# A change to a kernel

A Trainium2 kernel in raw Bass. Each change is traced through the code before it is run; then its result is given, and at the end why.

## The inputs

From the reference program:

~~~python
kernel_name = 'mk_gnn_resnorm_d4_gnn_r64_2c5da3'
~~~

The reference program's inputs, by name, type and shape:

~~~text
x: float32 [50000, 160]
src: int32 [25000]
dst: int32 [25000]
edge_attr_16: float32 [25000, 16]
edge_attr_4: float32 [25000, 4]
edge_attr_8: float32 [25000, 8]
node_vec1: float32 [50000, 1]
L0_gnn_Wfc1: float32 [16, 64]
L0_gnn_Wfc2: float32 [64, 192]
L0_gnn_Wsc0: float32 [64, 64]
L0_gnn_Wsc1: float32 [32, 32]
L0_gnn_Wl1_0: float32 [64, 64]
L0_gnn_Wl1_1: float32 [32, 32]
L0_gnn_Wl2_s: float32 [96, 64]
L0_gnn_Wl2_v: float32 [96, 32]
L0_gnn_Wa: float32 [96, 1]
L1_gnn_gamma_s: float32 [64]
L1_gnn_beta_s: float32 [64]
L1_gnn_gamma_v: float32 [32]
L1_gnn_Ws_src: float32 [64, 64]
L1_gnn_Wv_src: float32 [32, 32]
L1_gnn_Ws_dst: float32 [64, 64]
L1_gnn_Wv_dst: float32 [32, 32]
L1_gnn_W_rbf: float32 [16, 224]
L1_gnn_W_alpha: float32 [96, 64]
L1_gnn_alpha_dot: float32 [1, 4, 16]
L1_gnn_Ws_val: float32 [96, 64]
L1_gnn_Wv_val: float32 [128, 32]
L1_gnn_Wg: float32 [64, 32]
L1_gnn_w2_ss: float32 [64]
L1_gnn_w2_sv: float32 [64]
L1_gnn_w2_vs: float32 [32]
L1_gnn_w2_vv0: float32 [32]
L1_gnn_w2_vv1: float32 [32]
L1_gnn_Ws_vlin: float32 [96, 64]
L1_gnn_Wv_vlin: float32 [128, 32]
L1_gnn_Wps: float32 [64, 64]
L1_gnn_Wpv: float32 [32, 32]
L2_gnn_W1_s: float32 [64, 64]
L2_gnn_W1_v: float32 [32, 32]
L2_gnn_fc_w1: float32 [8, 64]
L2_gnn_fc_b1: float32 [64]
L2_gnn_fc_w2: float32 [64, 192]
L2_gnn_fc_b2: float32 [192]
L2_gnn_W2_s: float32 [96, 96]
L2_gnn_W2_v: float32 [96, 32]
L2_gnn_Wsc_s: float32 [64, 96]
L2_gnn_Wsc_v: float32 [32, 32]
L3_gnn_sc_w0: float32 [64, 64]
L3_gnn_sc_w1: float32 [32, 32]
L3_gnn_lin1_w0: float32 [64, 64]
L3_gnn_lin1_w1: float32 [32, 32]
L3_gnn_fc_w1: float32 [8, 64]
L3_gnn_fc_w2: float32 [64, 192]
L3_gnn_lin2_w0: float32 [96, 64]
L3_gnn_lin2_w1: float32 [96, 32]
L3_gnn_lin3_w: float32 [96, 1]
~~~

## The kernel

This version passes the check below. Parts that the changes do not touch are left out, as marked.

~~~python
import concourse.bass as bass
from concourse import mybir
from contextlib import ExitStack
import math
N = 50000
E = 25000
D = 160
CS, CV = 64, 32
TILE = 128
T = 4
GE = TILE * T
NG = -(-E // GE)
NG += NG % 2
EP = NG * GE
NC = -(-N // GE)
AW = 192
NB = 8
# ... lines 18 to 21 left out
i32 = mybir.dt.int32
# ... lines 23 to 27 left out
CONV = {
    0: dict(S=66, K=16, silu=1 / 4, scale=dict(E1=R8, E2=R32, F1=1.0, W1=R8, W2=R8, A1=R96, A2=R96 * R3,
                                            B1=R96, B2=R96, CN=1.0, SS=R8, SV=R32)),
    2: dict(S=96, K=8, silu=1.0, scale=dict(E1=R8, E2=R32, F1=1.0, W1=1.0, W2=1.0, A1=2 * R96,
                                          A2=2 * R96 * R3, B1=2 * R96, B2=2 * R96, SS=R8, SV=R32)),
    3: dict(S=65, K=8, silu=8 ** -0.5, scale=dict(E1=R8, E2=R32, F1=1.0, W1=R8, W2=R8, A1=R96 / 4,
                                                 A2=R96 * R3 / 4, B1=R96 / 4, B2=R96 / 4, SS=R8, SV=R32)),
}
MAGIC = 1.5 * 2 ** 23
SM = dict(b1=0, b2=1, gamma_s=3, gamma_v=4, beta=5, ss=6, sv=7, vs=8, vv0=9, vv1=10)
NSMALL = 11
R2 = 2 ** -0.5
ATT = dict(MS=(1.0, "gamma_s"), M1=(1.0, "gamma_v"), M2=(1.0, "gamma_v"),
           B1=(1.0, None), B2=(1.0, None), C=(1.0, None), D=(1.0, None), F=(1.0, None), G=(1.0, None),
           A1=(1.0, None), A2=(R3, None),
# ... lines 43 to 47 left out
ORDER = [("NT0", 6, 2, "nt_copied", 3, 1), ("NT1", 4, 2, "nt_copied", 3, 2), ("NT2", 0, 2, "nt_copied", 3, 3),
# ... lines 49 to 57 left out
SELF = {0: 64, 2: 96, 3: 64}
# ... lines 59 to 61 left out
SUM = {0: 4, 1: 3, 2: 6, 3: 5}
BLOCKS = [(layer, name) for layer in CONV for name in CONV[layer]["scale"]]
EDGE_BLOCKS = [b for b in BLOCKS if b[1] not in ("SS", "SV")]
def live(s, lag, count):
    return 0 <= s - lag < count if isinstance(s, int) else True
def steps(eng, count, body, lead=6, lag=3):
    for s in range(lead):
        body(s, s % 2)
    with eng.Fori(lead, count - 1, 2) as s:
        body(s, 0)
        body(s + 1, 1)
    for s in range(count, count + lag):
        body(s, s % 2)
def gnn_kernel(nc, t, out, layers=4):
    ctx = ExitStack()
    with ctx:
        def sb(name, shape, dt=fp32, scope=ctx):
            return scope.enter_context(nc.sbuf_tensor(name, shape, dt))
        def sems(prefix, names):
            return {n: ctx.enter_context(nc.semaphore(f"{prefix}_{n}")) for n in names.split()}
        x_table = [t["x"]] + [nc.dram_tensor(f"x_layer{l}", (N, D), fp32).ap() for l in (1, 2, 3)] + [out]
        if layers < 4:
            x_table[layers] = out
        agg_table = nc.dram_tensor("aggregates", (N, AW), fp32).ap()
        rden_d = nc.dram_tensor("reciprocal_denominators", (4, GE), fp32).ap()
        weights = sb("weights", [128, len(EDGE_BLOCKS), 128])
# ... lines 88 to 93 stand in the diff
        head_col = sb("layer1_head_columns", [128, 2])
        center = sb("centering", [128, 128])
        bias = sb("layer1_biases", [128, 1])
# ... lines 97 to 99 left out
        src_i = sb("src_index", [128, EP // TILE], i32)
        dst_i = sb("dst_index", [128, EP // TILE], i32)
        last_i = sb("last_index", [128, EP // TILE], i32)
# ... lines 103 to 105 left out
        goes_on = sb("segment_goes_on", [128, EP], u8)
        def V(name):
            return wl1[:, ATT_BLOCKS.index(name), :]
        def X(name):
            return head_w[:, HEAD.index(name), :]
# ... lines 111 to 118 stand in the diff
        sum_s = sb("running_scalars", [96, 2, GE])
        sum_v = sb("running_vectors", [96, 2, GE])
        agg_out = sb("agg_out", [128, 2, T, AW])
# ... lines 122 to 154 left out
        with ExitStack() as part:
            row_i = sb("dst_rows", [128, 2, GE + 1], i32, scope=part)
            attr_t = sb("edge_attr_rows", [16, 2, GE], scope=part)
            y_rows = sb("sh_rows", [96, 2, GE], scope=part)
            scaled = sb("scaled_x", [128, 2, T, 256], scope=part)
# ... lines 160 to 166 stand in the diff
            x_in = sb("x_chunk", [128, NB, T, D + 1], scope=part)
            agg_in = sb("agg_chunk", [128, NB, T, AW], scope=part)
# ... lines 169 to 187 left out
        psum = ctx.enter_context(nc.psum_tensor("psum", [128, 8, GE], fp32))
        def bank(b, rows=128):
# ... lines 190 to 197 stand in the diff
                                "gate_t gated gather0 gather1 gt_mm hs_mm hv_mm hx_s hx_v leaky m_copied maxed ms_mm "
                                "mv_mm neg nt nt_copied o_s o_v prods qy r_mm rden rec rec_out rows0 rows1 rstd "
                                "scan_s scan_v scatter0 scatter1 square squares step sums th val variance vv_mm vy w_mm "
                                "yq0 yq1 ys0 ys1 z")
        node_sems = sems("node", "act aggr agg_scaled agg_x applied eps feat gated half load0 load1 load2 load3 load4 load5 load6 load7 mid "
                                 "neg_mean res rstd shift stats store0 store1 store2 store3 tail transposed trig turn u_mm "
                                 "u_scaled xt_copied")
        NODE = {l: node_sems for l in range(4)}
        def edge_counts(l):
# ... lines 207 to 213 stand in the diff
        def chunks_of(b, bufs):
            return len(range(b, NC, bufs))
        def node_counts(l):
# ... lines 217 to 221 left out
            if l == 1:
                n.update(tail=0, transposed=0, xt_copied=0, u_mm=0)
# ... lines 224 to 231 left out
        def begin(l):
            base.clear()
            for group, counts in ((conv_sems, edge_counts), (node_sems, node_counts)):
                for name, sem in group.items():
                    base[sem.name] = sum(counts(k).get(name, 0) for k in range(l))
        def wait(eng, sem, value):
            if not isinstance(value, int) or value > 0:
                eng.wait_ge(sem, value + base.get(sem.name, 0))
        def at(sem, value):
            return value + base.get(sem.name, 0)
        def held(eng, value, sem=None):
            eng.lower_val(value + (base.get(sem.name, 0) if sem is not None else 0))
            return value
        block = ctx.enter_context(nc.Block())
        def apart(eng):
            eng.wait_ge(P["consts"], 3)
        def apart_from(eng, value):
            held(eng, value)
            apart(eng)
        def setup_sync(eng):
            first = 0
            for layer in CONV:
                n = sum(b[0] == layer for b in EDGE_BLOCKS)
                at_block = BLOCKS.index((layer, "E1")) * 128
                eng.dma_start(weights[:, first:first + n, :].rearrange("p b c -> p (b c)"),
# ... lines 257 to 262 stand in the diff
                return w1[rows, ATT_BLOCKS.index(name), :]
            lower, upper = slice(0, 64), slice(64, 128)
            eng.wait_ge(P["weights_in"], 64)
# ... lines 266 to 268 left out
            for k in range(2):
                cols = slice(32 * k, 32 * k + 32)
                for to, rows, name, of in (("Q1", lower, "US", upper), ("HD", slice(0, 96), "HD", slice(0, 96))):
                    eng.dma_start(X(to)[rows, cols].rearrange("p (h c) -> p h c", h=4),
# ... lines 273 to 279 left out
            for rows in (lower, upper):
                eng.dma_start(head_col[rows, :], t["small"][upper, SM["ss"]:SM["sv"] + 1]).then_inc(P["head_in"], 16)
            eng.wait_ge(P["self_zeroed"], 2)
            for k, (layer, ns) in enumerate(SELF.items()):
                ss, sv = BLOCKS.index((layer, "SS")) * 128, BLOCKS.index((layer, "SV")) * 128
                eng.dma_start(self_w[0:64, k, 0:ns], t["weights"][0:64, ss:ss + ns]).then_inc(P["self_in"], 16)
                eng.dma_start(self_w[64:128, k, ns:ns + 96], t["weights"][0:64, sv:sv + 96]).then_inc(P["self_in"], 16)
                for b in range(T):
                    eng.dma_start(tail_w[32 * b:32 * b + 32, k, 96 * (b % 2):96 * (b % 2) + 96],
                                  t["weights"][64:96, sv:sv + 96]).then_inc(P["self_in"], 16)
            eng.dma_start(src_i[:, :], t["src"]).then_inc(P["idx_in"], 16)
            eng.dma_start(dst_i[:, :], t["dst"]).then_inc(P["idx_in"], 16)
            eng.dma_start(last_i[:, :], t["dst_next"]).then_inc(P["idx_in"], 16)
# ... lines 293 to 303 left out
        def setup_tensor(eng):
            eng.wait_ge(P["weights_in"], 64)
# ... lines 306 to 310 left out
            eng.matmul(bank(1)[:, 0:128], center[:, :], V("MS"), start=True, stop=True).then_inc(P["centered"], 1)
        def setup_gpsimd(eng):
# ... lines 313 to 319 left out
            for half in (0, 64):
                eng.memset(center[half:half + 64, half:half + 64], -1.0 / 64).then_inc(P["centering"], 1)
                eng.wait_ge(P["centering"], 2 + half // 64)
            eng.memset(self_w[:, :, :], 0.0).then_inc(P["self_zeroed"], 1)
            eng.memset(tail_w[:, :, :], 0.0).then_inc(P["self_zeroed"], 1)
            eng.memset(agg_out[:, :, :, :], 0.0).then_inc(P["zeroed"], 1)
# ... lines 326 to 328 left out
        def setup_scalar(eng):
            eng.wait_ge(P["zeroed"], 1)
            zeros = agg_out[:, :, :, :].rearrange("p a t c -> p (a t c)")
            rows = 8 * TILE
            for c in range(N // rows):
                eng.dma_start(agg_table[c * rows:(c + 1) * rows, :].rearrange("(p j) c -> p (j c)", p=128),
                              zeros).then_inc(P["table_zeroed"], 16)
            left = N - N // rows * rows
            eng.dma_start(agg_table[N - left:N, :].rearrange("(p j) c -> p (j c)", j=8), zeros[0:left // 8, :])\
               .then_inc(P["table_zeroed"], 16)
# ... lines 339 to 344 stand in the diff
                if scale != 1.0:
                    eng.tensor_scalar(W(layer, name), W(layer, name), scale, None, ALU.mult).then_inc(P["scaled"], 1)
# ... lines 347 to 349 left out
            for name, (scale, col) in ATT.items():
                if col:
                    eng.tensor_scalar(V(name), V(name), scale, small[:, SM[col]:SM[col] + 1], ALU.mult, ALU.mult)\
                       .then_inc(P["scaled1"], 1)
                elif scale != 1.0:
                    eng.tensor_scalar(V(name), V(name), scale, None, ALU.mult).then_inc(P["scaled1"], 1)
# ... lines 356 to 362 left out
            eng.tensor_scalar(X("HD"), X("HD"), 0.5 * R3, small[:, SM["vv0"]:SM["vv0"] + 1], ALU.mult, ALU.mult)\
# ... lines 364 to 366 left out
                eng.tensor_copy(X("AD")[0:64, 32 * m:32 * m + 32].rearrange("p (h c) -> p h c", h=4),
                                V("US")[0:64, 64:68].unsqueeze(2).to_broadcast([64, 4, 8])).then_inc(P["head_ready"], 1)
# ... lines 369 to 375 stand in the diff
                   .then_inc(P["self_ready"], 1)
                eng.tensor_scalar(self_w[:, k, ns:ns + 96], self_w[:, k, ns:ns + 96], R32, None, ALU.mult)\
# ... lines 378 to 380 left out
            eng.tensor_tensor(same, last_i[:, :], dst_i[:, :], ALU.is_equal).then_inc(P["eq"], 1)
            eng.wait_ge(P["eq"], 1)
            eng.scalar_tensor_tensor(out=last_i[:, :], in0=same, scalar=BIG, in1=dst_i[:, :],
                                     op0=ALU.mult, op1=ALU.add).then_inc(P["last"], 1)
            eng.wait_ge(P["last"], 1)
            eng.tensor_scalar(dst_i[:, :], dst_i[:, :], float(N - 1), None, ALU.min).then_inc(P["clamp"], 1)
            def row(s, par):
                if live(s, 0, NG):
                    sem = P["rows_in1"] if par else P["rows_in0"]
                    wait(eng, sem, (s - par) * 8 + 16)
                    eng.tensor_tensor(goes_on[:, bass.ds(s * GE, GE)], row_i[:, par, 1:GE + 1], row_i[:, par, 0:GE],
                                      ALU.is_equal).then_inc(P["rows_done"], 1)
            steps(eng, NG, row, lag=0)
# ... lines 394 to 400 stand in the diff
            if l:
# ... lines 402 to 416 stand in the diff
            if l == 0:
                eng.wait_ge(P["idx_in"], 48)
            else:
# ... lines 420 to 461 stand in the diff
            rows_s = C["S"]
# ... lines 463 to 470 stand in the diff
                    wait(eng, S["transposed"], g - 1)
                    if l == 0:
                        eng.wait_ge(S["ya"], at(S["ya"], g + 1))
                    for b in range(T):
# ... lines 475 to 501 stand in the diff
                    r = psum[:, R0:R0 + 2, :].rearrange("p a (b c) -> p (a b) c", c=256)
                    rows = agg_out[:, par]
                    eng.activation(rows[:, :, 0:ns], r[:, :, 0:ns], ACT.Copy)
                    if l == 3:
                        eng.activation(rows[:, :, D:D + 1], r[:, :, 64:65], ACT.Copy)
# ... lines 507 to 513 stand in the diff
            rows_s = C["S"]
            if l == 0:
                eng.wait_ge(P["scaled"], n_scaled)
                eng.wait_ge(P["ident"], 1)
                eng.wait_ge(P["consts"], 3)
            def step(s, par):
                if live(s, 1, NG):
                    g, q = s - 1, 1 - par
# ... lines 522 to 568 stand in the diff
            if l == 0:
                eng.wait_ge(P["cols_in"], 16)
# ... lines 571 to 573 left out
            def step(s, par):
                if live(s, 0, NG):
                    g = s
                    tiles = bass.ds(g * T, T)
                    wait(eng, S["gather1"] if par else S["gather0"], (g - par) * 32 + 64)
                    if l == 0:
                        a = gathered[:, par, :, D:D + 1]
                        eng.tensor_copy(a_src[:, tiles].unsqueeze(2), a).then_inc(S["aprod"], 1)
                        eng.tensor_tensor(ya_col[:, tiles, :], y_col[:, tiles, :], a.to_broadcast([128, T, 4]), ALU.mult)\
                           .then_inc(S["ya"], 1)
                        eng.wait_ge(S["aprod"], at(S["aprod"], g + 1))
                        eng.wait_ge(S["ya"], at(S["ya"], g + 1))
                    wait(eng, S["transposed"], g - 1)
                    if l == 2:
                        eng.tensor_copy(scaled[:, par, :, 0:64], gathered[:, par, :, 0:64]).then_inc(S["xa"], 1)
                    else:
                        eng.tensor_tensor(scaled[:, par, :, 0:64], gathered[:, par, :, 0:64],
                                          a_src[:, tiles].unsqueeze(2).to_broadcast([128, T, 64]), ALU.mult)\
                           .then_inc(S["xa"], 1)
                    prod4 = xq_prod[:, :, :].rearrange("p t (u m) -> p t u m", m=3)
                    wait(eng, S["xq"], g)
                    eng.tensor_tensor(prod4, gathered[:, par, :, 64:D].rearrange("p t (u m) -> p t u m", m=3),
                                      y[:, tiles, 1:4].unsqueeze(2).to_broadcast([128, T, CV, 3]), ALU.mult)\
                       .then_inc(S["aprod_v"], 1)
                    eng.wait_ge(S["aprod_v"], at(S["aprod_v"], g + 1))
# ... lines 599 to 630 stand in the diff
                    if isinstance(g, int) and g == 0:
                        eng.wait_ge(P["table_zeroed"], table_zeroed)
                    r = psum[:, R0:R0 + 2, :].rearrange("p a (b c) -> p (a b) c", c=256)
                    f = fact[:, par]
                    eng.reciprocal(f[:, 0, :].unsqueeze(2), r[:, :, 65:66]).then_inc(S["fact"], 1)
                    eng.wait_ge(S["fact"], at(S["fact"], 3 * g + 1))
                    eng.tensor_tensor(f[:, 1, :].unsqueeze(2), r[:, :, 64:65], f[:, 0, :].unsqueeze(2), ALU.mult)\
                       .then_inc(S["fact"], 1)
                    eng.wait_ge(S["fact"], at(S["fact"], 3 * g + 2))
                    eng.tensor_tensor(f[:, 2, :], f[:, 1, :], f[:, 0, :], ALU.mult).then_inc(S["fact"], 1)
                    eng.wait_ge(S["fact"], at(S["fact"], 3 * g + 3))
                    rows = agg_out[:, par]
                    eng.tensor_tensor(rows[:, :, 0:64], r[:, :, 0:64],
                                      f[:, 2, :].unsqueeze(2).to_broadcast([128, T, 64]), ALU.mult)
                    eng.tensor_tensor(rows[:, :, 64:D].rearrange("p t (v m) -> p t v m", m=3),
# ... lines 646 to 652 stand in the diff
            for back in range(len(ORDER)):
                for k in reversed([k for k in users if back or k < n]):
                    _, _, lag, sem, per, upto = ORDER[k]
                    g = s - back - lag
                    if live(s - back, lag, NG):
                        apart_from(eng, g * per + upto)
                        wait(eng, EDGE[1][sem], g * per + upto)
                        return
                if isinstance(s, int) and back > s:
# ... lines 662 to 666 left out
        def attn_sync(eng):
            S = EDGE[1]
            stored(eng, 0)
            def step(s, par):
                if live(s, 0, NG):
                    cols = bass.ds(s * GE, GE)
# ... lines 673 to 699 left out
                if live(s, 1, NG):
                    g, q = s - 1, 1 - par
                    cols = bass.ds(g * GE, GE)
# ... lines 703 to 714 left out
        def attn_gpsimd(eng):
# ... lines 716 to 718 left out
            for s in range(NG + 7):
                par = s % 2
                if live(s, 2, NG):
                    a = s - 2
                    eng.wait_ge(S["rows1"] if par else S["rows0"], (a - par) * 16 + 32)
                    wait(eng, S["w_mm"], 6 * a)
# ... lines 725 to 730 left out
                if live(s, 0, NG):
                    wait(eng, S["applied"], s - 1)
                    wait(eng, S["applied_v"], s - 1)
                    for b in range(T):
                        col = s * T + b
                        for rows, idx in ((gathered, src_i), (gathered_d, dst_i)):
                            eng.indirect_dma_start(rows[:, par, b, 0:D], None, x_table[1][:, :],
                                                   bass.IndirectOffsetOnAxis(idx[:, col:col + 1], 0))\
                               .then_inc(S["gather1"] if par else S["gather0"], 16)
# ... lines 740 to 747 left out
                if live(s, 6, NG):
                    g = s - 6
                    sem = S["scatter1"] if par else S["scatter0"]
                    eng.wait_ge(S["agg"], g + 1)
                    for b in range(T):
                        col = g * T + b
                        eng.indirect_dma_start(agg_table[:, :], bass.IndirectOffsetOnAxis(last_i[:, col:col + 1], 0),
                                               agg_out[:, par, b, :], None, bounds_check=N - 1, oob_is_err=False)\
                           .then_inc(sem, 16)
        def attn_scalar(eng):
            S = EDGE[1]
            eng.wait_ge(P["bias"], 1)
            def step(s, par):
                if live(s, 2, NG):
                    g = s - 2
                    wait(eng, S["mv_mm"], g)
                    for k, rows in enumerate((128, 96, 96)):
                        eng.wait_ge(S["nt"], at(S["nt"], 3 * g + k + 1))
                        eng.activation(nt[0:rows, k, :], pbank(f"NT{k}", rows), ACT.Copy).then_inc(S["nt_copied"], 1)
                if live(s, 5, NG):
                    g, q = s - 5, 1 - par
                    eng.wait_ge(S["r_mm"], at(S["r_mm"], g + 1))
                    wait(eng, S["scatter1"] if q else S["scatter0"], (g - q) * 32)
                    rows = agg_out[:, q]
                    eng.activation(rows[:, :, 0:64], pbank("R0")[:, 0:256].rearrange("p (t c) -> p t c", c=64), ACT.Copy)
                    eng.activation(rows[:, :, 64:D].rearrange("p t (v m) -> p t v m", m=3),
                                   pbank("R1")[:, 0:384].rearrange("p (t m v) -> p t v m", t=T, m=3), ACT.Copy)\
                       .then_inc(S["agg"], 1)
# ... lines 776 to 829 left out
        def attn_tensor(eng):
            S = EDGE[1]
            eng.wait_ge(P["head_ready"], 8)
            def step(s, par):
                A, B, C = live(s, 2, NG), live(s, 3, NG), live(s, 4, NG)
# ... lines 835 to 911 left out
        def attn_vector(eng):
# ... lines 913 to 915 left out
            def step(s, par):
# ... lines 917 to 923 left out
                if live(s, 4, NG):
                    g = s - 4
                    first = isinstance(g, int) and g == 0
# ... lines 927 to 1038 left out
                    eng.tensor_tensor(dec[:, :], dec[:, :], a_max[:, 1:GE + 1], ALU.subtract).then_inc(S["step"], 1)
# ... lines 1040 to 1049 left out
        def node_steps(eng, body):
            lead = 2 * NB + (NC - 1) % NB
# ... lines 1052 to 1061 left out
        def node_sync(eng, l):
            S = NODE[l]
            def step(s, par):
                if live(s, 0, NC):
                    c = s
                    sem = S[f"load{par}"]
                    held(eng, c - NB + 1, S["res"])
                    apart(eng)
                    wait(eng, S["res"], c - NB + 1)
                    rows = bass.ds(chunk(c), GE)
                    if l == 0:
                        eng.dma_start(x_in[:, par, :, :].rearrange("p j c -> p (j c)"),
                                      x_table[0][rows, :].rearrange("(p j) c -> p (j c)", j=T)).then_inc(sem, 16)
                    else:
                        eng.dma_start(x_in[:, par, :, 0:D], x_table[l][rows, :].rearrange("(p j) c -> p j c", j=T))\
                           .then_inc(sem, 16)
                    eng.dma_start(agg_in[:, par, :, 0:agg_cols[l]],
                                  agg_table[rows, 0:agg_cols[l]].rearrange("(p j) c -> p j c", j=T)).then_inc(sem, 16)
                lag = SUM[l] + 4
                if live(s, lag, NC):
                    c, b = s - lag, (par - lag) % RB
                    held(eng, c + 1, S["applied"])
                    apart(eng)
                    eng.wait_ge(S["applied"], at(S["applied"], c + 1))
                    if isinstance(c, int) and c == NC - 1:
                        wait(eng, S[f"store{(NC - 2) % RB}"], 16 * chunks_of((NC - 2) % RB, RB))
                    eng.dma_start(x_table[l + 1][bass.ds(chunk(c), GE), :].rearrange("(p j) c -> p (j c)", j=T),
                                  y_out[:, b, :, :].rearrange("p j c -> p (j c)")).then_inc(S[f"store{b}"], 16)
# ... lines 1090 to 1093 left out
        def node_tensor(eng, l):
# ... lines 1095 to 1100 left out
            def step(s, par):
                if live(s, TURN, NC):
                    c, buf, q = s - TURN, (par - TURN) % NB, (par - TURN) % 2
                    value = held(eng, loaded(l, c, buf), S[f"load{buf}"])
                    before = held(eng, c - 1, S["xt_copied"])
                    apart(eng)
                    eng.wait_ge(S[f"load{buf}"], at(S[f"load{buf}"], value))
                    wait(eng, S["xt_copied"], before)
                    for b in range(T):
                        eng.transpose(psum[:, 2 * q, b * 128:b * 128 + 128], x_in[:, buf, b, 0:128], ident[:, :])
                    eng.wait_ge(S["tail"], at(S["tail"], c + 1))
                    eng.transpose(psum[:, 2 * q + 1, 0:128], x_tail[:, q, :], ident[:, :])\
                       .then_inc(S["transposed"], 1)
                if live(s, mm, NC):
                    c, q, k4 = s - mm, (par - mm) % 2, (par - mm) % 4
                    eng.wait_ge(S["xt_copied"], at(S["xt_copied"], c + 1))
                    wait(eng, S["mid"] if l == 2 else S["u_scaled"], c - 1)
                    for half in range(2):
                        o = psum[:, 4 + 2 * q + half, :].rearrange("p (b c) -> p b c", b=2)
                        for b in range(2):
                            eng.matmul(o[:, b, 0:ns + 96], x_t[:, k4, (2 * half + b) * 128:(2 * half + b) * 128 + 128],
                                       self_w[:, k, 0:ns + 96], start=b == 0, stop=False)
                    for half in range(2):
                        o = psum[:, 4 + 2 * q + half, :].rearrange("p (b c) -> p b c", b=2)
                        rows = slice(64 * half, 64 * half + 64)
                        op = eng.matmul(o[:, :, ns:ns + 96], x_t[rows, k4, T * 128:],
                                        tail_w[rows, k, :].rearrange("p (b c) -> p b c", b=2),
                                        start=False, stop=True)
                    op.then_inc(S["u_mm"], 1)
            node_steps(eng, step)
        def node_scalar(eng, l):
            S = NODE[l]
            def step(s, par):
                if l == 2 and live(s, SUM[l] - 1, NC):
                    lag = SUM[l] - 1
                    c, q = s - lag, (par - lag) % 2
                    eng.wait_ge(S["mid"], at(S["mid"], c + 1))
                    wait(eng, S["gated"], c - 1)
                    wait(eng, S["res"], c - 1)
                    eng.activation(gate[:, q, :, :], mid[:, q, :, 64:96], ACT.Silu).then_inc(S["act"], 1)
                    eng.activation(feat[:, q, :, 0:64], mid[:, q, :, 0:64], ACT.Silu).then_inc(S["feat"], 1)
                if l == 3 and live(s, TURN + 1, NC):
                    c, q = s - TURN - 1, (par - TURN - 1) % 2
                    eng.wait_ge(S["turn"], at(S["turn"], 4 * c + 4))
                    wait(eng, S["half"], c - 1)
                    eng.activation(trig[:, q], turn[:, q], ACT.Sin, scale=6.283185).then_inc(S["trig"], 1)
                lag = SUM[l] + 3
                if live(s, lag, NC):
                    c, buf = s - lag, (par - lag) % RB
                    eng.wait_ge(S["shift"], at(S["shift"], c + 1))
                    wait(eng, S[f"store{buf}"], (c - buf) * (16 // RB))
                    for b in range(T):
                        op = eng.activation(y_out[:, buf, b, :], res[:, buf, b, :], ACT.Identity,
                                            bias=shift[:, buf, b:b + 1], scale=rstd[:, buf, b:b + 1])
                    op.then_inc(S["applied"], 1)
                if l != 1 and live(s, TURN - 1, NC):
                    c, buf, q = s - TURN + 1, (par - TURN + 1) % NB, (par - TURN + 1) % 2
                    wait(eng, S[f"load{buf}"], loaded(l, c, buf))
                    wait(eng, S["transposed"], c - 1)
                    eng.activation(x_tail[:, q, :].rearrange("p (t c) -> p t c", t=T), x_in[:, buf, :, 128:D], ACT.Copy)\
                       .then_inc(S["tail"], 1)
                if l != 1 and live(s, TURN, NC):
                    c, q, k4 = s - TURN, (par - TURN) % 2, (par - TURN) % 4
                    eng.wait_ge(S["transposed"], at(S["transposed"], c + 1))
                    wait(eng, S["u_mm"], c - 3)
                    eng.activation(x_t[:, k4, :],
                                   psum[:, 2 * q:2 * q + 2, :].rearrange("p a c -> p (a c)")[:, 0:(T + 1) * TILE], ACT.Copy)\
                       .then_inc(S["xt_copied"], 1)
            node_steps(eng, step)
        def node_gpsimd(eng, l):
            S = NODE[l]
            agg_lag = {0: 3, 3: 4}.get(l, 0)
            def step(s, par):
# ... lines 1174 to 1195 left out
                if l == 2 and live(s, SUM[l] - 1, NC):
                    lag = SUM[l] - 1
# ... lines 1198 to 1204 left out
                lag = SUM[l] + 2
# ... lines 1206 to 1223 left out
        def node_vector(eng, l):
# ... lines 1225 to 1258 left out
            def step(s, par):
# ... lines 1260 to 1271 left out
                lag = SUM[l] + 1
# ... lines 1273 to 1362 left out
def packed_weights(w):
# ... lines 1364 to 1373 left out
    for layer, n in names.items():
# ... lines 1375 to 1377 left out
        fc2, ws, wv = g["fc2"], g["s"], g["v"]
# ... lines 1379 to 1408 left out
def packed_weights_1(w):
# ... lines 1410 to 1423 left out
    for m in range(3):
        put("M1")[m:96:3, 32 * m:32 * m + 32] = g["Wv_src"]
        put("M2")[m:96:3, 32 * m:32 * m + 32] = g["Wv_dst"]
        cols = slice(32 * m, 32 * m + 32)
# ... lines 1428 to 1460 left out
def kernel(**inputs):
# ... lines 1462 to 1480 left out
    small = np.zeros((128, NSMALL), np.float32)
    small[0:64, SM["b1"]] = w["L2_gnn_fc_b1"]
    b2 = w["L2_gnn_fc_b2"]
# ... lines 1484 to 1500 left out
    sh_big = np.repeat(sh[[0, 0, 0, 1, 2, 3, 2, 3, 1, 3, 1, 2]], 32, axis=0)
# ... lines 1502 to 1524 left out
~~~

## The check

Each version is built for the chip and then run in the instruction-level simulator with its race detector on. The run must end, and the outputs must be finite and agree with the reference within bounds. A version can fail by a data race, a semaphore race, a deadlock, NaN or inf, wrong values, a read of memory that it has not written, or a refusal by the build. The simulator fills memory that was never written with NaN and refuses most reads of bytes that still belong to an earlier tile.

## Change 1, to the kernel above

~~~diff
--- before.py
+++ after.py
@@ -88,6 +88,7 @@
         wl1 = sb("weights_layer1", [128, NW1, 128])
         small = sb("small_columns", [128, NSMALL])
         ident = sb("identity", [128, 128])
+        b1_col = sb("hidden_bias", [128, 2])
         self_w = sb("self_weights", [128, len(SELF), 192])
         tail_w = sb("self_weights_tail", [128, len(SELF), 192])
         head_w = sb("layer1_head_weights", [128, len(HEAD), 128])
@@ -111,8 +112,6 @@
         def W(layer, name):
             return weights[:, EDGE_BLOCKS.index((layer, name)), :]
         gathered = sb("gathered", [128, 2, T, D + 1])
-        idx_src = sb("gather_index", [128, 2, T], i32)
-        idx_last = sb("scatter_index", [128, 2, T], i32)
         vec_y = sb("vector_times_y", [96, GE])
         vec_m = sb("vector_message", [96, GE])
         fact = sb("mean_and_alpha", [128, 2, 3, T])
@@ -160,7 +159,7 @@
             xq_prod = sb("x1_times_y", [128, T, 96], scope=part)
             xt1 = sb("scaled_x_T1", [128, GE], scope=part)
             xt2 = sb("scaled_x_T2", [128, GE], scope=part)
-            hid = sb("hidden", [64, GE], scope=part)
+            hid = sb("hidden", [128, GE], scope=part)
             w_sb = sb("edge_weights", [128, 2, GE], scope=part)
             prod = sb("products", [128, 2, GE], scope=part)
         with ExitStack() as part:
@@ -190,8 +189,8 @@
             return psum[0:rows, b, :]
         P = sems("setup", "attr_in beta bias clamp cols_in consts eq ident ident0 idx_in last rows_done rows_in0 "
                           "rows_in1 scaled scaled1 attr_2 centered centering head_in head_ready head_zeroed self_in self_ready self_zeroed small_in table_zeroed weights_in zeroed")
-        conv_sems = sems("edge", "agg aprod aprod_v attr0 attr1 back e_mm fact gather0 gather1 hidden hidden_mm "
-                                 "index index_used products proj scan_s scan_v scatter0 scatter1 transposed vec_m "
+        conv_sems = sems("edge", "agg aprod aprod_v attr0 attr1 sh0 sh1 back e_mm fact gather0 gather1 hidden hidden_mm "
+                                 "products proj scan_s scan_v scatter0 scatter1 transposed vec_m "
                                  "vec_y w_copied w_mm xa xq xs_act xt_copied ya")
         EDGE = {0: conv_sems, 2: conv_sems, 3: conv_sems}
         EDGE[1] = sems("edge1", "a_less_max ad_mm agg applied applied_v av_mm carried carry decay den den_e den_t eps ex "
@@ -207,7 +206,7 @@
             if l == 1:
                 return {}
             n = {name: NG for name in conv_sems}
-            n.update(gather0=32 * NG, gather1=32 * NG, scatter0=32 * NG, scatter1=32 * NG, attr0=16 * NG, attr1=16 * NG)
+            n.update(gather0=32 * NG, gather1=32 * NG, scatter0=32 * NG, scatter1=32 * NG, attr0=8 * NG, attr1=8 * NG, sh0=8 * NG, sh1=8 * NG)
             if l:
                 n.update(ya=0, aprod=0, fact=0)
             return n
@@ -257,6 +256,13 @@
                               t["weights"][:, at_block:at_block + n * 128]).then_inc(P["weights_in"], 16)
                 first += n
             eng.dma_start(wl1[:, :, :].rearrange("p b c -> p (b c)"), t["weights1"]).then_inc(P["weights_in"], 16)
+            eng.wait_ge(P["weights_in"], 64)
+            for layer in CONV:
+                fc1, fc2 = BLOCKS.index((layer, "F1")) * 128, BLOCKS.index((layer, "W2")) * 128
+                eng.dma_start(W(layer, "F1")[0:16, 64:128], t["weights"][0:16, fc1:fc1 + 64]).then_inc(P["self_in"], 16)
+                eng.dma_start(W(layer, "W2")[64:128, :], t["weights"][0:64, fc2:fc2 + 128]).then_inc(P["self_in"], 16)
+            for half in (0, 64):
+                eng.dma_start(b1_col[half:half + 64, :], t["small"][0:64, SM["b1"]:SM["b1"] + 2]).then_inc(P["self_in"], 16)
             eng.dma_start(small[:, :], t["small"]).then_inc(P["small_in"], 16)
             w1 = t["weights1"].rearrange("p (b c) -> p b c", c=128)
             def block(name, rows):
@@ -339,6 +345,7 @@
         table_zeroed = 16 * (N // (8 * TILE) + 1)
         def setup_vector(eng):
             eng.wait_ge(P["weights_in"], 64)
+            eng.wait_ge(P["self_in"], 16 * (T + 2) * len(SELF) + 128)
             n = 0
             for layer, name in EDGE_BLOCKS:
                 scale = CONV[layer]["scale"][name]
@@ -369,7 +376,6 @@
             eng.wait_ge(P["centered"], 1)
             eng.tensor_copy(V("MS"), bank(1)[:, 0:128]).then_inc(P["head_ready"], 1)
             eng.tensor_copy(bias[:, 0:1], bank(0)[:, 0:1]).then_inc(P["bias"], 1)
-            eng.wait_ge(P["self_in"], 16 * (T + 2) * len(SELF))
             eng.tensor_scalar(tail_w[:, :, :], tail_w[:, :, :], R32, None, ALU.mult).then_inc(P["self_ready"], 1)
             for k, ns in enumerate(SELF.values()):
                 eng.tensor_scalar(self_w[:, k, 0:ns], self_w[:, k, 0:ns], R8, None, ALU.mult)\
@@ -394,7 +400,9 @@
         n_scaled1 = sum(v != (1.0, None) for v in ATT.values())
         n_scaled = sum(CONV[l]["scale"][b] != 1.0 for l, b in EDGE_BLOCKS)
         TA, TB, H, OS, OV2, OV3, E1, E2 = range(8)
-        W1, W2, R0 = TA, TB, OS
+        W1, W2, R0 = OS, OV2, E1
+        def steps_c(eng, body):
+            steps(eng, NG, body, lead=6, lag=6)
         def edge_sync(eng, l):
             S = EDGE[l]
             K = CONV[l]["K"]
@@ -402,15 +410,17 @@
                 stored(eng, l - 1)
             def step(s, par):
                 if live(s, 0, NG):
-                    held(eng, s - 1, S["hidden_mm"])
-                    held(eng, s - 1, S["vec_y"])
-                    apart(eng)
+                    apart_from(eng, held(eng, s - 1, S["hidden_mm"]))
                     wait(eng, S["hidden_mm"], s - 1)
-                    wait(eng, S["vec_y"], s - 1)
-                    sem = S["attr1"] if par else S["attr0"]
-                    eng.dma_start(attr_t[0:K, par, :], t[f"attr{K}"][:, bass.ds(s * GE, GE)]).then_inc(sem, 16)
-                    eng.dma_start(y_rows[:, par, :], t["sh_big"][96:192, bass.ds(s * GE, GE)]).then_inc(sem, 16)
-            steps(eng, NG, step, lag=0)
+                    eng.dma_start(attr_t[0:K, par, :], t[f"attr{K}"][:, bass.ds(s * GE, GE)])\
+                       .then_inc(S["attr1"] if par else S["attr0"], 16)
+                if live(s, 2, NG):
+                    g = s - 2
+                    apart_from(eng, held(eng, g - 1, S["vec_y"]))
+                    wait(eng, S["vec_y"], g - 1)
+                    eng.dma_start(y_rows[:, par, :], t["sh_big"][96:192, bass.ds(g * GE, GE)])\
+                       .then_inc(S["sh1"] if par else S["sh0"], 16)
+            steps(eng, NG, step, lag=2)
         def edge_gpsimd(eng, l):
             S = EDGE[l]
             width = D + 1 if l == 0 else D
@@ -420,42 +430,27 @@
                 stored(eng, l - 1)
             if l == 0:
                 eng.wait_ge(P["last"], 1)
-            def step(s, par):
-                held(eng, N - 1)
+            for s in range(NG + 6):
+                par = s % 2
                 if live(s, 0, NG):
-                    g = s
-                    read = held(eng, (g - par) * 32, S["gather0"])
-                    now, before = held(eng, g + 1, S["index"]), held(eng, g - 1, S["xs_act"])
-                    apart(eng)
-                    wait(eng, S["gather1"] if par else S["gather0"], read)
-                    eng.tensor_copy(idx_src[:, par, :], src_i[:, bass.ds(g * T, T)]).then_inc(S["index"], 1)
-                    apart(eng)
-                    wait(eng, S["xs_act"], before)
-                    wait(eng, S["xq"], before)
-                    wait(eng, S["xa"], before)
-                    eng.wait_ge(S["index"], at(S["index"], now))
+                    wait(eng, S["xs_act"], s - 1)
+                    wait(eng, S["xq"], s - 1)
+                    wait(eng, S["xa"], s - 1)
                     for b in range(T):
+                        col = s * T + b
                         eng.indirect_dma_start(gathered[:, par, b, 0:width], None, x_table[l][:, :],
-                                               bass.IndirectOffsetOnAxis(idx_src[:, par, b:b + 1], 0))\
+                                               bass.IndirectOffsetOnAxis(src_i[:, col:col + 1], 0))\
                            .then_inc(S["gather1"] if par else S["gather0"], 16)
-                if live(s, 3, NG):
-                    g = s - 3
-                    q = 1 - par
-                    sem = S["scatter1"] if q else S["scatter0"]
-                    if isinstance(g, int) and g == 0 and l == 0:
+                if live(s, 6, NG):
+                    g = s - 6
+                    if g == 0 and l == 0:
                         eng.wait_ge(P["table_zeroed"], table_zeroed)
-                    read, now = held(eng, (g - q) * 32, sem), held(eng, g + 1, S["agg"])
-                    apart(eng)
-                    wait(eng, sem, read)
-                    eng.tensor_copy(idx_last[:, q, :], last_i[:, bass.ds(g * T, T)]).then_inc(S["index_used"], 1)
-                    apart(eng)
-                    eng.wait_ge(S["index_used"], at(S["index_used"], now))
-                    eng.wait_ge(S["agg"], at(S["agg"], now))
+                    wait(eng, S["agg"], g + 1)
                     for b in range(T):
-                        eng.indirect_dma_start(agg_table[:, :], bass.IndirectOffsetOnAxis(idx_last[:, q, b:b + 1], 0),
-                                               agg_out[:, q, b, :], None, bounds_check=N - 1, oob_is_err=False)\
-                           .then_inc(sem, 16)
-            steps(eng, NG, step)
+                        col = g * T + b
+                        eng.indirect_dma_start(agg_table[:, :], bass.IndirectOffsetOnAxis(last_i[:, col:col + 1], 0),
+                                               agg_out[:, par, b, :], None, bounds_check=N - 1, oob_is_err=False)\
+                           .then_inc(S["scatter1"] if par else S["scatter0"], 16)
         def edge_scalar(eng, l):
             S = EDGE[l]
             C = CONV[l]
@@ -463,8 +458,32 @@
             ns = {0: 64, 2: 96, 3: 64}[l]
             y = y_col if l == 2 else ya_col
             if l == 2:
+                eng.wait_ge(P["self_in"], 16 * (T + 2) * len(SELF) + 128)
                 eng.wait_ge(P["small_in"], 16)
             def step(s, par):
+                if live(s, 1, NG):
+                    g = s - 1
+                    eng.wait_ge(S["transposed"], at(S["transposed"], g + 1))
+                    wait(eng, S["e_mm"], g)
+                    eng.activation(xt1[:, :], bank(TA), ACT.Copy)
+                    eng.activation(xt2[:, :], bank(TB), ACT.Copy).then_inc(S["xt_copied"], 1)
+                if live(s, 2, NG):
+                    g = s - 2
+                    eng.wait_ge(S["w_mm"], at(S["w_mm"], g + 1))
+                    wait(eng, S["products"], g)
+                    for k, b in enumerate((W1, W2)):
+                        if l == 2:
+                            op = eng.activation(w_sb[:, k, :], bank(b), ACT.Identity,
+                                                bias=small[:, SM["b2"] + k:SM["b2"] + k + 1])
+                        else:
+                            op = eng.activation(w_sb[:, k, :], bank(b), ACT.Copy)
+                    op.then_inc(S["w_copied"], 1)
+                if live(s, 1, NG):
+                    g = s - 1
+                    eng.wait_ge(S["hidden_mm"], at(S["hidden_mm"], g + 1))
+                    wait(eng, S["w_mm"], g)
+                    bias = b1_col[:, 0:1] if l == 2 else 0.0
+                    eng.activation(hid[:, :], bank(H), ACT.Silu, bias=bias, scale=C["silu"]).then_inc(S["hidden"], 1)
                 if live(s, 0, NG):
                     g = s
                     wait(eng, S["gather1"] if par else S["gather0"], (g - par) * 32 + 64)
@@ -475,27 +494,8 @@
                         op = eng.activation(scaled[:, par, b, 64:224], gathered[:, par, b, 0:D], ACT.Copy,
                                             scale=y[:, bass.ds(g * T + b, 1), 0:1].rearrange("p t c -> p (t c)"))
                     op.then_inc(S["xs_act"], 1)
-                if live(s, 1, NG):
-                    g = s - 1
-                    eng.wait_ge(S["transposed"], at(S["transposed"], g + 1))
-                    wait(eng, S["e_mm"], g)
-                    eng.activation(xt1[:, :], bank(TA), ACT.Copy)
-                    eng.activation(xt2[:, :], bank(TB), ACT.Copy).then_inc(S["xt_copied"], 1)
-                    eng.wait_ge(S["hidden_mm"], at(S["hidden_mm"], g + 1))
-                    wait(eng, S["w_mm"], g)
-                    bias = small[0:64, SM["b1"]:SM["b1"] + 1] if l == 2 else 0.0
-                    eng.activation(hid[:, :], bank(H, 64), ACT.Silu, bias=bias, scale=C["silu"]).then_inc(S["hidden"], 1)
-                    eng.wait_ge(S["w_mm"], at(S["w_mm"], g + 1))
-                    wait(eng, S["products"], g)
-                    for k, b in enumerate((W1, W2)):
-                        if l == 2:
-                            op = eng.activation(w_sb[:, k, :], bank(b), ACT.Identity,
-                                                bias=small[:, SM["b2"] + k:SM["b2"] + k + 1])
-                        else:
-                            op = eng.activation(w_sb[:, k, :], bank(b), ACT.Copy)
-                    op.then_inc(S["w_copied"], 1)
-                if live(s, 2, NG) and l:
-                    g = s - 2
+                if live(s, 4, NG) and l:
+                    g = s - 4
                     eng.wait_ge(S["back"], at(S["back"], g + 1))
                     sem = S["scatter1"] if par else S["scatter0"]
                     wait(eng, sem, (g - par) * 32)
@@ -507,7 +507,7 @@
                     op = eng.activation(rows[:, :, ns:ns + 96].rearrange("p t (v m) -> p t v m", m=3),
                                         r[:, :, 128:224].rearrange("p t (m v) -> p t v m", m=3), ACT.Copy)
                     op.then_inc(S["agg"], 1)
-            steps(eng, NG, step)
+            steps_c(eng, step)
         def edge_tensor(eng, l):
             S = EDGE[l]
             C = CONV[l]
@@ -522,47 +522,52 @@
                     eng.wait_ge(S["xs_act"], at(S["xs_act"], g + 1))
                     eng.wait_ge(S["xq"], at(S["xq"], g + 1))
                     eng.wait_ge(S["xa"], at(S["xa"], g + 1))
-                    wait(eng, S["w_copied"], g)
+                    wait(eng, S["xt_copied"], g)
                     for b in range(T):
                         eng.transpose(psum[:, TA, b * 128:b * 128 + 128], scaled[:, q, b, 0:128], ident[:, :])
                         op = eng.transpose(psum[:, TB, b * 128:b * 128 + 128], scaled[:, q, b, 128:256], ident[:, :])
                     op.then_inc(S["transposed"], 1)
-                    wait(eng, S["attr1"] if q else S["attr0"], (g - q) * 16 + 32)
+                    wait(eng, S["attr1"] if q else S["attr0"], (g - q) * 8 + 16)
                     wait(eng, S["hidden"], g)
-                    eng.matmul(bank(H, 64), W(l, "F1")[0:C["K"], 0:64], attr_t[0:C["K"], q, :], start=True, stop=True)\
+                    eng.matmul(bank(H), W(l, "F1")[0:C["K"], :], attr_t[0:C["K"], q, :], start=True, stop=True)\
                        .then_inc(S["hidden_mm"], 1)
                 if live(s, 2, NG):
                     g = s - 2
+                    eng.wait_ge(S["hidden"], at(S["hidden"], g + 1))
+                    wait(eng, S["scan_s"], g - 1)
+                    wait(eng, S["vec_y"], g - 1)
+                    eng.matmul(bank(W1), W(l, "W1")[0:64, :], hid[0:64, :], start=True, stop=True)
+                    eng.matmul(bank(W2), W(l, "W2")[64:128, :], hid[64:128, :], start=True, stop=True)\
+                       .then_inc(S["w_mm"], 1)
+                    eng.wait_ge(S["xt_copied"], at(S["xt_copied"], g + 1))
+                    wait(eng, S["products"], g)
+                    wait(eng, S["agg"], g - 2)
+                    eng.matmul(bank(E1), W(l, "E1"), xt1[:, :], start=True, stop=True)
+                    eng.matmul(bank(E2), W(l, "E2"), xt2[:, :], start=True, stop=True).then_inc(S["e_mm"], 1)
+                if live(s, 3, NG):
+                    g = s - 3
                     eng.wait_ge(S["products"], at(S["products"], g + 1))
                     wait(eng, S["vec_m"], g)
                     eng.matmul(bank(OV3, 96), W(l, "B2")[:, 0:96], prod[:, 1, :], start=True, stop=True)
-                    wait(eng, S["agg"], g)
-                    eng.matmul(bank(OS, rows_s), W(l, "A1")[:, 0:rows_s], prod[:, 0, :], start=True, stop=False)
+                    wait(eng, S["w_copied"], min(g + 2, NG) if isinstance(g, int) else g + 2)
+                    eng.matmul(bank(OS, rows_s), W(l, "A1")[64:128, 0:rows_s], prod[64:128, 0, :], start=True, stop=False)
+                    eng.matmul(bank(OV2, 96), W(l, "B1")[0:64, 0:96], prod[0:64, 0, :], start=True, stop=True)
                     if l == 0:
                         eng.matmul(bank(OS, rows_s), W(l, "CN")[0:1, 0:rows_s], ones_row[:, :], start=False, stop=False)
-                    eng.matmul(bank(OS, rows_s), W(l, "A2")[:, 0:rows_s], prod[:, 1, :], start=False, stop=True)
-                    eng.matmul(bank(OV2, 96), W(l, "B1")[:, 0:96], prod[:, 0, :], start=True, stop=True)\
+                    eng.matmul(bank(OS, rows_s), W(l, "A2")[:, 0:rows_s], prod[:, 1, :], start=False, stop=True)\
                        .then_inc(S["proj"], 1)
-                if live(s, 1, NG):
-                    g = s - 1
-                    eng.wait_ge(S["hidden"], at(S["hidden"], g + 1))
-                    eng.wait_ge(S["xt_copied"], at(S["xt_copied"], g + 1))
-                    eng.matmul(bank(W1), W(l, "W1")[0:64, :], hid[:, :], start=True, stop=True)
-                    eng.matmul(bank(W2), W(l, "W2")[0:64, :], hid[:, :], start=True, stop=True).then_inc(S["w_mm"], 1)
-                    wait(eng, S["products"], g)
-                    eng.matmul(bank(E1), W(l, "E1"), xt1[:, :], start=True, stop=True)
-                    eng.matmul(bank(E2), W(l, "E2"), xt2[:, :], start=True, stop=True).then_inc(S["e_mm"], 1)
-                if live(s, 2, NG):
-                    g = s - 2
+                if live(s, 4, NG):
+                    g = s - 4
                     eng.wait_ge(S["scan_s"], at(S["scan_s"], g + 1))
                     eng.wait_ge(S["scan_v"], at(S["scan_v"], g + 1))
+                    eng.wait_ge(S["products"], at(S["products"], min(g + 3, NG) if isinstance(g, int) else g + 3))
                     for b in range(T):
                         o = psum[:, R0 + b // 2, (b % 2) * 256:(b % 2) * 256 + 256]
                         eng.transpose(o[:, 0:rows_s], sum_s[0:rows_s, par, b * 128:b * 128 + 128],
                                       ident[0:rows_s, 0:rows_s])
                         op = eng.transpose(o[:, 128:224], sum_v[:, par, b * 128:b * 128 + 128], ident[0:96, 0:96])
                     op.then_inc(S["back"], 1)
-            steps(eng, NG, step)
+            steps_c(eng, step)
         def edge_vector(eng, l):
             S = EDGE[l]
             rows_s = CONV[l]["S"]
@@ -599,32 +604,32 @@
                     eng.tensor_reduce(scaled[:, par, :, 224:256], prod4, AX.X, ALU.add).then_inc(S["xq"], 1)
                 if live(s, 2, NG):
                     g = s - 2
+                    eng.wait_ge(S["w_copied"], at(S["w_copied"], g + 1))
+                    eng.wait_ge(S["e_mm"], at(S["e_mm"], g + 1))
+                    wait(eng, S["proj"], g)
+                    eng.tensor_tensor(prod[:, 0, :], w_sb[:, 0, :], bank(E1), ALU.mult)
+                    eng.tensor_tensor(prod[:, 1, :], w_sb[:, 1, :], bank(E2), ALU.mult).then_inc(S["products"], 1)
+                if live(s, 3, NG):
+                    g, q = s - 3, 1 - par
                     cols = bass.ds(g * GE, GE)
                     eng.wait_ge(S["proj"], at(S["proj"], g + 1))
-                    wait(eng, S["attr1"] if par else S["attr0"], (g - par) * 16 + 32)
-                    eng.tensor_tensor(vec_y[:, :], bank(OV2, 96), y_rows[:, par, :], ALU.mult).then_inc(S["vec_y"], 1)
+                    wait(eng, S["sh1"] if q else S["sh0"], (g - q) * 8 + 16)
+                    eng.tensor_tensor(vec_y[:, :], bank(OV2, 96), y_rows[:, q, :], ALU.mult).then_inc(S["vec_y"], 1)
                     wait(eng, S["back"], g - 1)
                     first = isinstance(g, int) and g == 0
                     wait(eng, S["scan_s"], g)
-                    eng.tensor_tensor_scan(sum_s[0:rows_s, par, :], goes_on[0:rows_s, cols], bank(OS, rows_s),
-                                           0.0 if first else sum_s[0:rows_s, 1 - par, GE - 1:GE],
+                    eng.tensor_tensor_scan(sum_s[0:rows_s, q, :], goes_on[0:rows_s, cols], bank(OS, rows_s),
+                                           0.0 if first else sum_s[0:rows_s, par, GE - 1:GE],
                                            ALU.mult, ALU.add).then_inc(S["scan_s"], 1)
                     eng.wait_ge(S["vec_y"], at(S["vec_y"], g + 1))
                     wait(eng, S["scan_v"], g)
                     eng.tensor_tensor(vec_m[:, :], vec_y[:, :], bank(OV3, 96), ALU.add).then_inc(S["vec_m"], 1)
                     eng.wait_ge(S["vec_m"], at(S["vec_m"], g + 1))
-                    eng.tensor_tensor_scan(sum_v[:, par, :], goes_on[0:96, cols], vec_m[:, :],
-                                           0.0 if first else sum_v[:, 1 - par, GE - 1:GE],
+                    eng.tensor_tensor_scan(sum_v[:, q, :], goes_on[0:96, cols], vec_m[:, :],
+                                           0.0 if first else sum_v[:, par, GE - 1:GE],
                                            ALU.mult, ALU.add).then_inc(S["scan_v"], 1)
-                if live(s, 1, NG):
-                    g = s - 1
-                    eng.wait_ge(S["w_copied"], at(S["w_copied"], g + 1))
-                    eng.wait_ge(S["e_mm"], at(S["e_mm"], g + 1))
-                    wait(eng, S["proj"], g)
-                    eng.tensor_tensor(prod[:, 0, :], w_sb[:, 0, :], bank(E1), ALU.mult)
-                    eng.tensor_tensor(prod[:, 1, :], w_sb[:, 1, :], bank(E2), ALU.mult).then_inc(S["products"], 1)
-                if live(s, 2, NG) and l == 0:
-                    g = s - 2
+                if live(s, 4, NG) and l == 0:
+                    g = s - 4
                     eng.wait_ge(S["back"], at(S["back"], g + 1))
                     sem = S["scatter1"] if par else S["scatter0"]
                     wait(eng, sem, (g - par) * 32)
@@ -646,7 +651,7 @@
                                       r[:, :, 128:224].rearrange("p t (m v) -> p t v m", m=3),
                                       f[:, 2, :].unsqueeze(2).unsqueeze(3).to_broadcast([128, T, CV, 3]), ALU.mult)\
                        .then_inc(S["agg"], 1)
-            steps(eng, NG, step)
+            steps_c(eng, step)
         def bank_free(eng, s, name):
             n = NAMES.index(name)
             users = [k for k in range(len(ORDER)) if ORDER[k][1] == ORDER[n][1]]
~~~

### Trace

1. The diff, hunk by hunk.
 - SBUF: `b1_col` [128, 2] is added. `idx_src` and `idx_last` are dropped. `hid` goes from 64 to 128 partitions.
 - Semaphores: `sh0` and `sh1` are added, `index` and `index_used` are dropped. The totals of attr and sh become `8 * NG`.
 - `setup_sync`: eight new DMAs on `self_in` fill `F1[0:16, 64:128]`, `W2[64:128]` and `b1_col`. `setup_vector` moves its `self_in` wait to the front.
 - Banks: W1 and W2 move from TA, TB (0, 1) to OS, OV2 (3, 4). R0 moves from OS to E1, so it covers banks 6 and 7. `steps_c` has lag 6.
 - `edge_sync`: y rows load two steps later. `edge_gpsimd`: unrolled loop, direct indices, scatter at lag 6.
 - `edge_scalar`: reordered, with `agg` at lag 4.
 - `edge_tensor`: W/E at lag 2, proj at lag 3, back at lag 4, A1/B1 split by rows.
 - `edge_vector`: products at lag 2, scans at lag 3, layer 0 `agg` at lag 4.

2. Setup counts. The old total is 16·6·3 = 288. The new DMAs number 3·2 + 2 = 8, hence +128, which the wait states. The overlays follow `eng.wait_ge(P["weights_in"], 64)`, the four loads (three layers and `wl1`). The scaling in `setup_vector` follows all of them. `edge_tensor` waits for `scaled` in layer 0, so the overlay is ordered before the matmuls, unscaled blocks included. `b1_col` is read only in layer 2, behind the same `self_in` total. The printed part of the sync path to these DMAs waits for `self_zeroed`, which gpsimd posts; lines 266-268 and 273-279 are not printed.

3. Operand shapes. F1 gives 128 output rows from K = 16 or 8, so `hid` holds two copies. W1 reads `hid[0:64]`, and W2 reads `hid[64:128]` with `W2[64:128]`, so partitions match. They go to banks 3 and 4. The Trainium skill's PSUM page warns about different row tiles writing one bank at once. A1 (rows 64:128) and CN (row 0) both write OS in layer 0, but B1 on rows 0:64 stands between them, occupies CN's rows and was issued after A1. Matmuls start and complete in program order, as the TensorE page says, so CN follows the end of A1. Whether A1 rows 0:64 and B1 rows 64:128 are zero depends on packing lines not printed.

4. Loads. NG is 49 raised to 50. `steps` runs 0..5, pairs 6..49, then the tail. One parity sees 25 loads of 16, or 400 = 8·50. For g = 3, q = 1 the wait is 2·8 + 16 = 32, the second odd load. For y rows g = s − 2 keeps parity `par`, and the reader at s − 3 uses q = 1 − par, the parity of its g. Lag 2 covers s = 51, g = 49. Overwriting attr waits for `hidden_mm` ≥ s − 1, group s − 2. y rows wait for `vec_y` ≥ g − 1, group g − 2. Both match two slots.

5. Gpsimd. Gather s waits for `xs_act`, `xq` and `xa` ≥ s − 1, which frees the slot of group s − 2. Scatter g waits for `agg` ≥ g + 1, and `agg` g waits for (g − par)·32, all earlier scatters of its parity. The indices are read from `src_i` and `last_i`, waited for at layer 0. The removed index copies leave no reader behind.

6. OS and OV2 in a middle step, s = 20. W(18) waits for `scan_s` ≥ 17 and `vec_y` ≥ 17, so group 16, the last proj (issued at s = 19), has been read. proj(17) waits for `w_copied` ≥ 19, so W(18) has been copied out. In the tail, s = 52, g = 49 uses min(51, 50) = 50. These banks are properly exchanged.

7. Does s = 20 deadlock? Tensor posts `transposed`(19) and `hidden_mm`(19), then W(18) and E(18). Scalar then does `xt_copied`(19), `w_copied`(18) and `hidden`(19). Tensor does proj(17). Vector does products(18), which needs proj count 18 (group 17). Tensor's back(16) waits for products ≥ 19. Every wait points to something earlier, so the cycle does not close.

8. E1 and E2 (6, 7) in the middle. E(18) waits for `wait(eng, S["agg"], g - 2)` = 16, so groups 0..15 have been read from R0; back(15) at s = 19 was the last writer. Back(16) follows products(18). Back(16) also follows the wait for agg(15), through E(18) in the same step. So the order between one back and the previous group's `agg` rests solely on the wait inside `live(s, 2, NG)`.

9. Does that wait exist in the tail? `live(s, 2, NG)` holds to s = 51, where g = 49 and `agg` ≥ 47 covers groups 0..46. Then back(47) is issued. At s = 52 the lag-2 block is dead, yet `live(s, 4, NG)` holds with g = 48. Back(48) writes banks 6 and 7, which still hold back(47) until agg(47) reads them.

10. Waits of tensor at s = 52. proj(49) waits for products 50, `vec_m` ≥ 49 and `w_copied` 50. Back(48) waits for `scan_s` 49, `scan_v` 49 and products min(51, 50) = 50. In layer 0, vector at s = 51 issues products(49), then vec_y, scan_s, vec_m and scan_v of group 48, and only then agg(47), starting with `eng.reciprocal(f[:, 0, :].unsqueeze(2), r[:, :, 65:66])`. All counts that back(48) needs are posted before agg(47) on that queue. `agg` ≥ 48 is not among them, and no scatter semaphore is waited for by tensor.

11. Could another chain close it? The `xt_copied` and `hidden` waits belong to dead blocks. The next unguarded pair is s = 53: back(49) waits for `scan_s` 50, which vector posts at s = 52 before agg(48). In layers 2 and 3 `agg` is on scalar, and the scans wait only for `back` ≥ g − 1, not for `agg`. Nothing there closes it either.

12. The old tail was covered, since proj in the same block group carried `wait(eng, S["agg"], g)` ahead of every back. That line is among those removed. In timing, scan_v(48) releases the tensor transposes just as vector begins its multi-instruction agg(47), so the overlap is close and the banks are the same.

13. Weighing. Setup, parity, steady-state bank exchange and liveness close on printed waits. The drain of layer 0 leaves the transposes of group 48 unordered with the reads of group 47 in banks 6 and 7, on every schedule. A race detector should report this before wrong values could be compared. The forecast is a data race on PSUM.

Verdict before the run: it fails with a data race (chance of passing: 6 in 100).

### Result

The version failed with a data race.

~~~text
PsumBankConflict: PSUM bank conflict (core 0): PE WRITE(psum) and the earlier DVE READ(psum) both use PSUM bank 6, partitions 0-31, and nothing orders them: the earlier instruction is DVE instruction #886 and engine PE is only synchronized with DVE instructions through #885.
Prior Instruction I-17217 : DVE Reciprocal wait:S[edge_scatter1]>=1472 out=[dt.float32@mean_and_alpha_set+12:[[24, 128], [1, 4]]] in=[dt.float32@psum_set+3137:[[4096, 128], [256, 4]]]  update:S[edge_fact]++1
Current Instruction I-13492 :  PE Matmult wait:S[edge_products]>=50 out=[dt.float32@psum_set+3072:[[4096, 128], [1, 66]]] in=[dt.float32@identity_set:[[128, 66], [1, 66]], dt.float32@running_scalars_set:[[1024, 66], [1, 128]]] start_tensor_calc=True stop_tensor_calc=True is_transpose=True tile_size=(128, 128) tile_position=(0, 0) 
~~~

## Trying a fix

Steps 9 and 10 found it: DVE #886, the `Reciprocal` waiting for `edge_scatter1` 1472 = 46·32, is agg(47); the PE transpose waiting for `edge_products` 50 is back(48), synchronized only through #885. Back itself must wait for `agg` ≥ g, which covers both drain steps and all layers.

~~~diff
--- before.py
+++ after.py
@@ -562,4 +562,5 @@
                     eng.wait_ge(S["scan_v"], at(S["scan_v"], g + 1))
                     eng.wait_ge(S["products"], at(S["products"], min(g + 3, NG) if isinstance(g, int) else g + 3))
+                    wait(eng, S["agg"], g)
                     for b in range(T):
                         o = psum[:, R0 + b // 2, (b % 2) * 256:(b % 2) * 256 + 256]
~~~

Back(48) now waits for `agg` 48, and back(49) for 49, so the previous reads of banks 6 and 7 end first. Agg(47) needs only back(47) and scatters through group 45, all issued without back(48), so no cycle arises. In the loop the count equals the one E already awaits. The remaining risk is a fault in layers 2 and 3 or at a layer boundary, which the first stop hid and unprinted lines govern. Chance of passing: 85 in 100.

The patched version passed the check.

The run confirms that the added wait ends the reported conflict and that layers 2 and 3 pass; the patched version was not run on a chip. The patch cures the fault: it gives up only the unsafe overlap in the drain, and no printed place needs the same mend. In the forecast, "needs only back(47)" is false: in layer 0 agg(47) also stands behind products(49) and the scans of group 48, none of which needs back(48).

## Why change 1 failed

The deciding rule is in the message and in the Trainium skill's PSUM page: a TensorE write and a VectorE read in one bank and quadrant at once collide, with error status and wrong reads. A chip would be exposed to that, and to data overwritten before it is read; not run. Before the change, proj's `wait(eng, S["agg"], g)` protected the transposes in every step, the drain included.

The trace in hindsight. The forecast was right; steps 9 and 10 decided it.

Step 8 is false in "rests solely on the wait inside `live(s, 2, NG)`": back(16) also waits for `products` ≥ 19. Products(18) follows agg(15) on the vector queue in layer 0, and in layers 2 and 3 it needs `w_copied`(18), which follows agg(15) on scalar.

Step 11 is false in "the scans wait only for `back` ≥ g − 1": they also wait for `proj`, the previous scans and `vec_m`.

Step 2 is loose in "The printed part of the sync path to these DMAs waits for `self_zeroed`": the eight new DMAs are issued before that wait, and only the older `self_in` DMAs follow it.

Step 3 is unsupported in "so CN follows the end of A1": ordered starts and completions do not make one start after another ends. The pass does not settle that on a chip.

Steps 2 and 3 left unprinted lines open; the patched version now shows that setup and packing satisfy the check.

To carry over. When a pipeline is deepened and the reuse of a PSUM bank or other buffer is guarded by a wait in an earlier-lag block or by a count clamped with `min(..., NG)`, trace the drain steps where that block is dead or the clamp holds. Check there that the last reader of the old contents is still waited for, directly or through another wait.
